# A change to a kernel

A Trainium2 kernel in raw Bass. Each change is traced through the code before it is run; then its result is given, and at the end why.

## The inputs

The reference program's inputs, by name, type and shape:

~~~text
x: float32 [16, 512, 128]
adj: float32 [16, 512, 512]
L0_gnn_weight: float32 [128, 128]
L0_gnn_bias: float32 [128]
L0_ffn_Wr: float32 [128, 8]
L0_ffn_br: float32 [8]
L0_ffn_ln_g: float32 [8, 128]
L0_ffn_ln_b: float32 [8, 128]
L0_ffn_W1: float32 [8, 128, 512]
L0_ffn_b1: float32 [8, 512]
L0_ffn_W2: float32 [8, 512, 128]
L0_ffn_b2: float32 [8, 128]
~~~

## The kernel

This version passes the check below. Parts that the changes do not touch are left out, as marked.

~~~python
import concourse.bass as bass
from concourse import mybir
from contextlib import ExitStack
FP32 = mybir.dt.float32
FP32R = mybir.dt.float32r
BF16 = mybir.dt.bfloat16
I32 = mybir.dt.int32
ALU = mybir.AluOpType
ACT = mybir.ActivationFunctionType
AX = mybir.AxisListType
P = 128
LN_EPS = 1e-5
BIG = 3.0e38
def build(nc, x, adj, gnn_w, gnn_b, wr, br, ln_g, ln_b, w1, b1, w2, b2, out):
    B, N, D = x.shape
    E = wr.shape[1]
    H = w1.shape[2]
    Q = N // P
    HC = H // P
    K = 2
    TOK = B * N
    UNITS = B // 2
    UT = 2 * Q
    J = 4
    TILE = J * P
# ... lines 26 to 30 left out
    BW = HC + 1
    NS = 4
    MAXT = TOK // TILE
    MAGIC = 0x5F3759DF
    ctx = ExitStack()
    with ctx:
        def sb(name, shape, dt=FP32, stack=ctx):
            return stack.enter_context(nc.sbuf_tensor(name, shape, dt))
        def sem(name):
            return ctx.enter_context(nc.semaphore(name))
        sorted_rows = nc.dram_tensor("sorted_rows", [DUMMY + TILE, RW], FP32, kind="Internal").ap()
        result_rows = nc.dram_tensor("result_rows", [TOK * K, D], FP32, kind="Internal").ap()
        ident = sb("ident", [P, P])
        before = sb("before", [P, P], BF16)
        ones = sb("ones", [P, P], BF16)
        ones_row = sb("ones_row", [1, P])
        prefer_low = sb("prefer_low", [P, E])
# ... lines 48 to 52 left out
        br_sb = sb("br_sb", [P, E])
        VR = E * HC + 3 * E
        vecs = sb("vecs", [VR, P])
        vecT = sb("vecT", [P, VR])
# ... lines 57 to 60 left out
        x_all = sb("x_all", [P, B, Q, D])
        w1pack = sb("w1pack", [P, E, 2, H], FP32R)
        w2pack = sb("w2pack", [P, E, 2, HC * D], FP32R)
        bpack = sb("bpack", [P, E, BW])
# ... lines 65 to 68 left out
        def sa(name, shape, dt=FP32):
            return sb(name, shape, dt, part_a)
# ... lines 71 to 73 left out
        gT = [sa(f"gT{g}", [P, N]) for g in range(2)]
        z = [sa(f"z{g}", [P, Q, D]) for g in range(2)]
        zT = [sa(f"zT{g}", [P, N]) for g in range(2)]
        w1raw = [sa(f"w1raw{s}", [P, H]) for s in range(2)]
        w2raw = [sa(f"w2raw{s}", [P, HC, D]) for s in range(2)]
        w1g = sa("w1g", [P, H])
        stats = sa("stats", [P, 2, UT, 6])
        dif, spr, tot, sq, var = (sa(n, [P, 2, UT]) for n in ("dif", "spr", "tot", "sq", "var"))
        arg = sa("arg", [P, 3, UT])
        half_bits = sa("half_bits", [P, 3, UT], I32)
        guess = sa("guess", [P, 3, UT])
        newton_a = sa("newton_a", [P, 3, UT])
# ... lines 86 to 92 stand in the diff
        lg2 = sa("lg2", [P, UT, E])
        top1, top2, gap, key1, key2, e2, den = (
            sa(n, [P, UT]) for n in ("top1", "top2", "gap", "key1", "key2", "e2", "den"))
        eq1, eq2, kk1, kk2, pos = (sa(n, [P, UT, E]) for n in ("eq1", "eq2", "kk1", "kk2", "pos"))
        onehot = sa("onehot", [P, K, UT, E])
        sel = sa("sel", [P, UT, E], BF16)
        place = sa("place", [P, K, UT, E])
        sel_sum = sa("sel_sum", [P, E])
        sel_before = sa("sel_before", [P, E], BF16)
        cnt, nt, one8, t_end, t_start, base_row = (
            sa(n, [1, E]) for n in ("cnt", "nt", "one8", "t_end", "t_start", "base_row"))
        thr = sa("thr", [1, MAXT])
# ... lines 105 to 110 left out
        w1buf = [sb(f"w1buf{s}", [P, 2, H], FP32R) for s in range(2)]
# ... lines 112 to 116 left out
        h = sb("h", [P, HC, TILE])
        h_hi = [sb(f"h_hi{s}", [P, HC, TILE], FP32R) for s in range(2)]
        h_lo = [sb(f"h_lo{s}", [P, HC, TILE], FP32R) for s in range(2)]
        yT = sb("yT", [P, TILE])
        ys = [sb(f"ys{s}", [P, J, D]) for s in range(2)]
        result_row = [sb(f"result_row{s}", [P, J], I32) for s in range(2)]
        y2 = [sb(f"y2_{s}", [P, Q, K * D]) for s in range(NS)]
        fin = [sb(f"fin{s}", [P, Q, D]) for s in range(2)]
        bank = [ctx.enter_context(nc.psum_tensor(f"bank{i}", [P, 512], FP32)) for i in range(8)]
# ... lines 126 to 137 stand in the diff
        psYt = bank[6]
        x_in = [sem(f"x_in{s}") for s in range(2)]
        small_loaded = sem("small_loaded")
        adj_loaded = [sem(f"adj_loaded{g}") for g in range(2)]
        raw_in = [sem(f"raw_in{s}") for s in range(2)]
        pool_const = sem("pool_const")
        dve_const = sem("dve_const")
        vecs_turned = sem("vecs_turned")
        vecT_ready = sem("vecT_ready")
        dummy_written = sem("dummy_written")
        stats_x = sem("stats_x")
        stats_x1 = sem("stats_x1")
        norm = sem("norm")
        z_ready = sem("z_ready")
        xn_ready = sem("xn_ready")
# ... lines 153 to 157 left out
        x1_ready = sem("x1_ready")
        z_turned = sem("z_turned")
        zT_ready = sem("zT_ready")
        l_done = sem("l_done")
        rows_ready = sem("rows_ready")
        route = sem("route")
        exp_ready = sem("exp_ready")
        rank_done = sem("rank_done")
# ... lines 166 to 172 left out
        w1_in = [sem(f"w1_in{s}") for s in range(2)]
# ... lines 174 to 177 left out
        h_done = sem("h_done")
        gelu_done = sem("gelu_done")
        hi_done = sem("hi_done")
        h_split = sem("h_split")
        y_done = sem("y_done")
# ... lines 183 to 191 left out
        NORM = 20
        ROUTE = 24
        POOL_CONST = 7
        DVE_CONST = 12
        def at(u, per, k=0, step=2):
            j, b = u
            return per * b + k if j is None else j * (step * per) + (per * b + k)
        def tat(t, per, k=0):
            return at(t, per, k, NS)
# ... lines 201 to 204 left out
        def unit_slot(u, per):
            j, b = u
            r = per * (b // 2 + 1)
            return r if j is None else j * per + r
        def off(u, d):
            return (u[0], u[1] + d)
        def number(u, step, scale=1, add=0):
            j, b = u
            n = scale * b + add
            return n if j is None else j * (step * scale) + n
        def cut(n, size=1):
            return slice(n, n + size) if isinstance(n, int) else bass.ds(n, size)
        def graph(u, g):
            return cut(number(u, 2, 2, g))
        def real_unit(u):
            return u[0] is not None or 0 <= u[1] < UNITS
        def first(u):
            return u[0] is None and u[1] == 0
        def early(eng, value):
            return value if isinstance(value, int) else eng.snap(eng.to_reg(value))
# ... lines 225 to 242 left out
        def real_tile(t):
            return t[0] is not None or 0 <= t[1] < TILES
# ... lines 245 to 250 left out
        def _(sp):
# ... lines 252 to 297 left out
            def expert_of(t):
                return sp.value_load(tab_e[0:1, cut(number(t, NS))], min_val=0, max_val=E - 1)
            def row_of(t):
                return sp.value_load(tab_row[0:1, cut(number(t, NS))], min_val=0, max_val=DUMMY)
            def load_w(t, e, pack, buf, sems):
                s = t[1] % 2
                sp.dma_start(buf[s][:, :, :].rearrange("p a n -> p (a n)").bitcast(FP32),
                             pack[:, cut(e), :, :].rearrange("p o a n -> p (o a n)").bitcast(FP32)).then_inc(sems[s], 16)
            def load_rows(t, e, row):
                s = t[1] % NS
                sp.dma_start(xt[s][:, :, :].rearrange("p j c -> p (j c)"),
                             sorted_rows[bass.ds(row, TILE), :].rearrange("(p j) c -> p (j c)", j=J)).then_inc(xt_in[s], 16)
                sp.dma_start(bbuf[s][:, :], bpack[:, cut(e), :].rearrange("p o b -> p (o b)")).then_inc(xt_in[s], 16)
            sp.wait_ge(w_lo, 2 * UNITS)
            sp.wait_ge(rows_ready, 9 * UNITS)
            for b in range(2):
                e = expert_of((None, b))
                load_w((None, b), e, w1pack, w1buf, w1_in)
                load_w((None, b), e, w2pack, w2buf, w2_in)
            for u in range(2):
                sp.wait_ge(scattered[u], UNITS // 2 * UT * K * 16)
            sp.wait_ge(dummy_written, 16)
# ... lines 320 to 338 stand in the diff
                    load_w(off(t, 2), e2nd, w2pack, w2buf, w2_in)
            walk_tiles(sp, tile)
            for s in range(2):
                sp.wait_ge(y_scattered[s], (TILES + 1 - s) // 2 * J * 16)
            for s in range(NS):
                sp.dma_start(y2[s][:, :, :], res_g[s]).then_inc(y2_loaded[s], 16)
            with sp.Fori(0, B // NS - 1) as j:
                for s in range(NS):
                    sp.wait_ge(sum2, j * NS + (s + 1))
                    sp.dma_start(y2[s][:, :, :], res_g[bass.ds(j * NS + (s + NS), 1)].rearrange("o p q c -> p (o q) c"))\
                        .then_inc(y2_loaded[s], 16)
        @block.scalar
        def _(act):
            act.dma_start(wg_sb[:, :], gnn_w).then_inc(small_loaded, 16)
            act.dma_start(vecs[0:E * HC, :], b1.rearrange("e (c p) -> (e c) p", p=P)).then_inc(small_loaded, 16)
            for n, v in enumerate((ln_g, ln_b, b2)):
                act.dma_start(vecs[E * HC + n * E:E * HC + (n + 1) * E, :], v).then_inc(small_loaded, 16)
            act.dma_start(bias_row[:, :, :], gnn_b.unsqueeze(0).unsqueeze(0).to_broadcast([1, Q, D])).then_inc(small_loaded, 16)
            act.dma_start(wr_sb[:, :], wr).then_inc(small_loaded, 16)
            act.dma_start(br_sb[:, :], br.partition_broadcast(P)).then_inc(small_loaded, 16)
            def norm_x(u, g):
                p = u[1] % 2
                ready = early(act, at(u, NORM, NORM))
                act.wait_ge(pool_const, 1)
                act.wait_ge(norm, ready)
                if not first(u):
                    used = early(act, at(off(u, -1), 2, g + 1))
                    act.wait_ge(pool_const, 1)
                    act.wait_ge(g_done, used)
# ... lines 368 to 374 stand in the diff
                for r in range(Q):
                    act.wait_ge(adj_turned, at(u, UT, g * Q + r + 1))
                    act.activation(adjT[g][:, r, :], psT[r % 2][:, :], ACT.Copy).then_inc(adjT_ready, 1)
            def copy_gT(u, g):
                if not first(u):
                    act.wait_ge(w_done, at(off(u, -1), 2, g + 1))
                act.wait_ge(g_done, at(u, 2, g + 1))
                act.activation(gT[g][:, :], psG[:, :], ACT.Copy).then_inc(gT_ready, 1)
            def copy_zT(u, g):
# ... lines 384 to 390 stand in the diff
            def weights_hi(u):
                s = u[1] % 2
                e = cut(number(u, 2))
                ready = early(act, unit_slot(u, 32))
                scale = gcol[:, e]
                act.wait_ge(vecT_ready, 1)
                act.wait_ge(raw_in[s], ready)
                if not first(u):
                    used = early(act, at(off(u, -1), 2, 2))
                    act.wait_ge(vecT_ready, 1)
                    act.wait_ge(w_lo, used)
                act.activation(w1g[:, :], w1raw[s][:, :], ACT.Identity, scale=scale).then_inc(w_hi, 1)
                act.activation(w1pack[:, e, 0, :].rearrange("p o h -> p (o h)"), w1raw[s][:, :], ACT.Identity, scale=scale)\
                    .then_inc(w_hi, 1)
                act.activation(w2pack[:, e, 0, :].rearrange("p o h -> p (o h)"),
                               w2raw[s][:, :, :].rearrange("p c d -> p (c d)"), ACT.Copy).then_inc(w_hi, 1)
            def unit(u):
                if real_unit(u):
# ... lines 409 to 431 stand in the diff
                        act.wait_ge(vecT_ready, 1)
# ... lines 433 to 443 stand in the diff
                act.wait_ge(y_done, tat(t, 1, 1))
                act.activation(yT[:, :], psY[:, :], ACT.Identity, bias=bbuf[t[1] % NS][:, HC:HC + 1]).then_inc(yT_ready, 1)
            act.wait_ge(table, 20)
            gelu((None, 0))
            def tile(t):
                if real_tile(off(t, 1)):
                    gelu(off(t, 1))
                copy_yT(t)
            walk_tiles(act, tile)
# ... lines 453 to 463 left out
        def _(pe):
            def turn_adj(u, g):
                pe.wait_ge(adj_loaded[g], at(u, 16, 16))
                for r in range(Q):
                    if not (first(u) and g == 0 and r < 2):
                        pe.wait_ge(adjT_ready, at(u, UT, g * Q + r - 1))
                    for q in range(Q):
                        last = nc.tensor.transpose(psT[r % 2][:, q * P:(q + 1) * P], adj_sb[g][:, q, r * P:(r + 1) * P], ident[:, :])
                    last.then_inc(adj_turned, 1)
            def aggregate(u, g):
# ... lines 474 to 477 left out
                for r in range(Q):
                    last = nc.tensor.matmul(psG[:, :], xn[g][:, r, :], adjT[g][:, r, :], start=(r == 0), stop=(r == Q - 1))
                last.then_inc(g_done, 1)
            def project(u, g):
                if not first(u):
                    pe.wait_ge(x1_ready, at(off(u, -1), 2, g + 1))
                nc.tensor.matmul(psO[g][:, :], ones_row[:, :], bias_row[:, :, :].rearrange("o q d -> o (q d)"), start=True, stop=False)
                pe.wait_ge(gT_ready, at(u, 2, g + 1))
                for q in range(Q):
                    last = nc.tensor.matmul(psO[g][:, q * D:(q + 1) * D], gT[g][:, q * P:(q + 1) * P], wg_sb[:, :],
                                            start=False, stop=(q == Q - 1))
# ... lines 489 to 498 stand in the diff
                if not first(u) and g == 0:
                    pe.wait_ge(route, at(off(u, -1), ROUTE, 2))
                for q in range(Q):
                    last = nc.tensor.matmul(psL[:, g * Q + q, :], zT[g][:, q * P:(q + 1) * P], wr_sb[:, :], start=True, stop=True)
                if g == 1:
                    s = u[1] % 2
                    pe.wait_ge(raw_in[s], unit_slot(u, 32))
                    for c in range(HC):
                        last = nc.tensor.matmul(psB1[:, c:c + 1], w1raw[s][:, c * P:(c + 1) * P], bcol[:, cut(number(u, 2))],
                                                start=True, stop=True)
                last.then_inc(l_done, 1)
            def rank(u):
                pe.wait_ge(route, at(u, ROUTE, 15))
                nc.tensor.matmul(psR[:, :, :], before[:, :], sel[:, :, :], start=True, stop=False)
                nc.tensor.matmul(psR[:, :, :], ones[:, :], sel_before[:, :].unsqueeze(1).to_broadcast([P, UT, E]), start=False, stop=False)
                for t in range(UT - 1):
                    last = nc.tensor.matmul(psR[:, t + 1:UT, :], ones[:, :],
                                            sel[:, t:t + 1, :].to_broadcast([P, UT - 1 - t, E]), start=False, stop=(t == UT - 2))
                last.then_inc(rank_done, 1)
            def unit(u):
                if real_unit(u):
                    aggregate(u, 0)
# ... lines 521 to 538 stand in the diff
            nc.tensor.transpose(psVec, vecs[:, :], ident[0:VR, 0:VR]).then_inc(vecs_turned, 1)
            turn_adj((None, 0), 0)
            pe.wait_ge(vecT_ready, 1)
            walk(pe, unit, 0, UNITS + 2, 2, UNITS - 2)
            pe.wait_ge(route, ROUTE * UNITS)
            nc.tensor.matmul(psCnt, ones[:, :], sel_before[:, :], start=True, stop=True).then_inc(counted, 1)
            def turn_x(t):
                s = t[1] % NS
                pe.wait_ge(xt_in[s], by_slot(t, 32, NS))
                if t[0] is not None or t[1] >= 1:
                    pe.wait_ge(x_split, tat(t, 2))
                for i in range(J):
                    last = nc.tensor.transpose(psX[:, i * P:(i + 1) * P], xt[s][:, i, 0:D], ident[:, :])
# ... lines 552 to 563 left out
            def down(t):
# ... lines 565 to 568 left out
                for c in range(HC):
# ... lines 570 to 573 left out
                    last = nc.tensor.matmul(psY[:, :], lo, h_hi[p][:, c, :], start=False, stop=(c == HC - 1))
                last.then_inc(y_done, 1)
            def turn_y(t):
# ... lines 577 to 579 left out
                for i in range(J):
                    last = nc.tensor.transpose(psYt[:, i * P:(i + 1) * P], yT[:, i * P:(i + 1) * P], ident[:, :])
# ... lines 582 to 597 left out
        def _(dve):
            V = nc.vector
            V.memset(ones[:, :], 1.0).then_inc(dve_const, 1)
            V.memset(ones_row[:, :], 1.0).then_inc(dve_const, 1)
            V.memset(pad_tile[:, :, :], 0.0).then_inc(dve_const, 1)
            dve.wait_ge(dve_const, 3)
            V.memset(pad_tile[:, :, D:D + 1].bitcast(I32), NOWHERE).then_inc(dve_const, 1)
            V.memset(sel_before[:, :], 0.0).then_inc(dve_const, 1)
            V.memset(one8[:, :], 1.0).then_inc(dve_const, 1)
            V.memset(stats[:, :, :, :], 1.0).then_inc(dve_const, 1)
            dve.wait_ge(pool_const, POOL_CONST)
            V.tensor_scalar(region_of[:, :], iota_i[:, 0:E], float(REGION), None, ALU.mult).then_inc(dve_const, 1)
            V.tensor_scalar(prefer_low[:, :], iota_i[:, 0:E], -1.0, float(E), ALU.mult, ALU.add).then_inc(dve_const, 1)
            V.tensor_scalar(thr[:, :], iota_i[0:1, 0:MAXT], float(TILE), None, ALU.mult).then_inc(dve_const, 1)
# ... lines 612 to 723 stand in the diff
                dve.wait_ge(exp_ready, at(u, 1, 1))
                V.tensor_scalar(den[:, :], e2[:, :], 1.0, None, ALU.add).then_inc(route, 1)
                dve.wait_ge(route, r(16))
                V.reciprocal(rows[p][:, :, 0, D + 1], den[:, :]).then_inc(route, 1)
                dve.wait_ge(route, r(17))
                V.tensor_tensor(rows[p][:, :, 1, D + 1], rows[p][:, :, 0, D + 1], e2[:, :], ALU.mult).then_inc(route, 1)
                dve.wait_ge(rank_done, at(u, 1, 1))
                V.tensor_tensor(pos[:, :, :], psR[:, :, :], per_expert(region_of), ALU.add).then_inc(route, 1)
                dve.wait_ge(route, r(19))
                for k in range(K):
                    V.tensor_tensor(place[:, k, :, :], onehot[:, k, :, :], pos[:, :, :], ALU.mult).then_inc(route, 1)
                dve.wait_ge(route, r(21))
                with nc.allow_low_precision(reason="a sum of one whole number below 2^24 and zeros"):
                    V.tensor_reduce(slot[p][:, :, :], place[:, :, :, :], AX.X, ALU.add).then_inc(route, 1)
                V.tensor_reduce(sel_sum[:, :], sel[:, :, :].rearrange("p t e -> p e t"), AX.X, ALU.add).then_inc(route, 1)
                dve.wait_ge(route, r(23))
                V.tensor_tensor(sel_before[:, :], sel_before[:, :], sel_sum[:, :], ALU.add).then_inc(route, 1)
            def weights_lo(u):
                s = u[1] % 2
                e = cut(number(u, 2))
                dve.wait_ge(w_hi, at(u, 3, 3))
                V.tensor_tensor(w1pack[:, e, 1, :].rearrange("p o h -> p (o h)"), w1g[:, :],
                                w1pack[:, e, 0, :].rearrange("p o h -> p (o h)").bitcast(FP32), ALU.subtract).then_inc(w_lo, 1)
# ... lines 747 to 768 stand in the diff
            dve.wait_ge(vecT_ready, 1)
            V.tensor_copy(bpack[:, :, HC], b2col).then_inc(vecT_ready, 1)
            walk(dve, unit, 0, UNITS + 2, 2, UNITS - 2)
            n = [0]
            def step(ins):
                n[0] += 1
                ins.then_inc(table, 1)
                dve.wait_ge(table, n[0])
            te = [1, TILES, E]
            dve.wait_ge(counted, 1)
            step(V.tensor_copy(cnt[:, :], psCnt[0:1, :]))
            step(V.tensor_tensor(base_row[:, :], cnt[:, :], region_of[0:1, :], ALU.add))
# ... lines 781 to 807 left out
            def split_h(t, c):
                p = t[1] % 2
                if c == 0 and (t[0] is not None or t[1] >= 2):
                    dve.wait_ge(y_done, tat(off(t, -1), 1))
                if c < 2:
                    dve.wait_ge(hi_done, tat(t, 2, c + 1))
                else:
                    dve.wait_ge(gelu_done, tat(t, HC, c + 1))
                    V.tensor_copy(h_hi[p][:, c, :], h[:, c, :]).then_inc(h_split, 1)
                    dve.wait_ge(h_split, tat(t, 6, (3, 5)[c - 2]))
                V.tensor_tensor(h_lo[p][:, c, :], h[:, c, :], h_hi[p][:, c, :].bitcast(FP32), ALU.subtract).then_inc(h_split, 1)
            def finish(t):
                s, p = t[1] % NS, t[1] % 2
                if t[0] is not None or t[1] >= 2:
                    dve.wait_ge(y_scattered[p], by_slot(off(t, -2), J * 16, 2))
                V.tensor_copy(result_row[p][:, :], xt[s][:, :, D:D + 1].bitcast(I32).rearrange("p j o -> p (j o)"))\
                    .then_inc(ys_ready, 1)
                dve.wait_ge(y_turned, tat(t, 1, 1))
# ... lines 826 to 842 stand in the diff
                    split_h(off(t, 1), 2)
                    split_h(off(t, 1), 3)
            walk_tiles(dve, tile)
            finish((None, TILES - 1))
            def combine(j, s, g0):
                f = (s + g0) % 2
                xs = x_all[:, cut(s + g0 if j is None else j * NS + (s + g0)), :, :].rearrange("p o q d -> p (o q) d")
                dve.wait_ge(y2_loaded[s], 16 if j is None else j * 16 + 32)
                V.tensor_tensor(xs, xs, y2[s][:, :, 0:D], ALU.add).then_inc(sum1, 1)
                if j is not None or s >= 2:
                    dve.wait_ge(stored[f], s // 2 * 16 if j is None else j * 32 + (s // 2 + 2) * 16)
                dve.wait_ge(sum1, s + 1 if j is None else j * NS + (NS + s + 1))
                V.tensor_tensor(fin[f][:, :, :], xs, y2[s][:, :, D:2 * D], ALU.add).then_inc(sum2, 1)
# ... lines 856 to 861 left out
        def _(pool):
# ... lines 863 to 893 left out
            def send(t):
                p = t[1] % 2
                both_in = early(pool, tat(t, 2, 2))
# ... lines 897 to 921 left out
~~~

## The check

Each version is built for the chip and then run in the instruction-level simulator with its race detector on. The run must end, and the outputs must be finite and agree with the reference within bounds. A version can fail by a data race, a semaphore race, a deadlock, NaN or inf, wrong values, a read of memory that it has not written, or a refusal by the build. The simulator fills memory that was never written with NaN and refuses most reads of bytes that still belong to an earlier tile.

## Change 1, to the kernel above

~~~diff
--- before.py
+++ after.py
@@ -86,7 +86,7 @@
         newton_b = sa("newton_b", [P, 3, UT])
         rstd = [sa(f"rstd{u}", [P, 3, UT]) for u in range(2)]
         mean2 = [sa(f"mean2_{u}", [P, UT]) for u in range(2)]
-        shift1 = [sa(f"shift1_{u}", [P, UT]) for u in range(2)]
+        shift = [sa(f"shift{u}", [P, 2, UT]) for u in range(2)]
         rows = [sa(f"rows{u}", [P, UT, K, RW]) for u in range(2)]
         slot = [sa(f"slot{u}", [P, K, UT], I32) for u in range(2)]
         lg = sa("lg", [P, UT, E])
@@ -126,12 +126,12 @@
         psT = [bank[0], bank[1]]
         psG = bank[2]
         psO = [bank[3], bank[4]]
-        psZ = bank[5]
+        psZ = [bank[5], bank[7]]
         psL = bank[6][:, 0:UT * E].rearrange("p (t e) -> p t e", e=E)
         psB1 = bank[6][:, UT * E:UT * E + HC]
+        psR = bank[6][:, 128:128 + UT * E].rearrange("p (t e) -> p t e", e=E)
+        psCnt = bank[6][:, 256:256 + E]
         psVec = bank[6][:, 384:384 + VR]
-        psR = bank[7][:, 0:UT * E].rearrange("p (t e) -> p t e", e=E)
-        psCnt = bank[7][:, UT * E:UT * E + E]
         psH = [bank[c] for c in range(HC)]
         psX = bank[4]
         psY = bank[5]
@@ -320,19 +320,19 @@
             sp.wait_ge(pads_written, 16 * E)
             for b in range(3):
                 load_rows((None, b), expert_of((None, b)), row_of((None, b)))
+            e = expert_of((None, 2))
+            sp.wait_ge(h_done, HC)
+            load_w((None, 2), e, w1pack, w1buf, w1_in)
             def tile(t):
-                if real_tile(off(t, 2)):
-                    e2nd = expert_of(off(t, 2))
                 if real_tile(off(t, 3)):
                     e3rd, row = expert_of(off(t, 3)), row_of(off(t, 3))
-                if real_tile(off(t, 2)):
-                    sp.wait_ge(h_done, tat(t, HC, HC))
-                    load_w(off(t, 2), e2nd, w1pack, w1buf, w1_in)
-                if real_tile(off(t, 3)):
+                    sp.wait_ge(h_done, tat(t, HC, 2 * HC))
+                    load_w(off(t, 3), e3rd, w1pack, w1buf, w1_in)
                     if t[0] is not None or t[1] >= 1:
                         sp.wait_ge(ys_ready, tat(off(t, -1), 2, 2))
                     load_rows(off(t, 3), e3rd, row)
                 if real_tile(off(t, 2)):
+                    e2nd = expert_of(off(t, 2))
                     used_w2 = early(sp, tat(t, 1, 1))
                     sp.wait_ge(table, 20)
                     sp.wait_ge(y_done, used_w2)
@@ -368,7 +368,20 @@
                 for q in range(Q):
                     t = g * Q + q
                     act.activation(xn[g][:, q, :], x_all[:, graph(u, g), q, :].rearrange("p o d -> p (o d)"), ACT.Identity,
-                                   bias=shift1[p][:, t:t + 1], scale=rstd[p][:, 1, t:t + 1]).then_inc(xn_ready, 1)
+                                   bias=shift[p][:, 1, t:t + 1], scale=rstd[p][:, 1, t:t + 1]).then_inc(xn_ready, 1)
+            def norm_z(u):
+                p = u[1] % 2
+                ready = early(act, at(off(u, 2), NORM, NORM))
+                act.wait_ge(pool_const, 1)
+                act.wait_ge(norm, ready)
+                if not first(u):
+                    used = early(act, at(off(u, -1), 2, 2))
+                    act.wait_ge(pool_const, 1)
+                    act.wait_ge(z_turned, used)
+                for t in range(UT):
+                    g, q = divmod(t, Q)
+                    act.activation(z[g][:, q, :], x_all[:, graph(u, g), q, :].rearrange("p o d -> p (o d)"), ACT.Identity,
+                                   bias=shift[p][:, 0, t:t + 1], scale=rstd[p][:, 0, t:t + 1]).then_inc(z_ready, 1)
             def copy_adjT(u, g):
                 if not first(u):
                     act.wait_ge(g_done, at(off(u, -1), 2, g + 1))
@@ -384,7 +397,7 @@
                 if not first(u):
                     act.wait_ge(l_done, at(off(u, -1), 2, g + 1))
                 act.wait_ge(z_turned, at(u, 2, g + 1))
-                act.activation(zT[g][:, :], psZ[:, :], ACT.Copy).then_inc(zT_ready, 1)
+                act.activation(zT[g][:, :], psZ[g][:, :], ACT.Copy).then_inc(zT_ready, 1)
             def exp_gap(u):
                 act.wait_ge(route, at(u, ROUTE, 10))
                 act.activation(e2[:, :], gap[:, :], ACT.Exp).then_inc(exp_ready, 1)
@@ -409,23 +422,28 @@
                     copy_gT(u, 0)
                     copy_adjT(u, 1)
                     weights_hi(u)
+                if real_unit(off(u, -2)):
+                    exp_gap(off(u, -2))
+                if real_unit(off(u, -1)):
+                    norm_z(off(u, -1))
+                if real_unit(u):
                     copy_gT(u, 1)
                 if real_unit(off(u, 1)):
+                    copy_adjT(off(u, 1), 0)
                     norm_x(off(u, 1), 0)
-                    norm_x(off(u, 1), 1)
                 if real_unit(off(u, -1)):
                     copy_zT(off(u, -1), 0)
                     copy_zT(off(u, -1), 1)
                 if real_unit(off(u, 1)):
-                    copy_adjT(off(u, 1), 0)
-                if real_unit(off(u, -2)):
-                    exp_gap(off(u, -2))
+                    norm_x(off(u, 1), 1)
             norm_x((None, 0), 0)
             norm_x((None, 0), 1)
             copy_adjT((None, 0), 0)
             walk(act, unit, 0, UNITS + 2, 2, UNITS - 2)
             def gelu(t):
                 s, p = t[1] % NS, t[1] % 2
+                if t[0] is not None or t[1] >= 2:
+                    act.wait_ge(y_done, tat(off(t, -1), 1))
                 for c in range(HC):
                     if t[0] is not None or t[1] >= 1:
                         used = early(act, tat(off(t, -1), 6, (1, 2, 4, 6)[c]))
@@ -433,11 +451,9 @@
                         act.wait_ge(h_split, used)
                     act.wait_ge(h_done, tat(t, HC, c + 1))
                     act.activation(h[:, c, :], psH[c][:, :], ACT.Gelu, bias=bbuf[s][:, c:c + 1]).then_inc(gelu_done, 1)
-                    if c < 2:
-                        if t[0] is not None or t[1] >= 2:
-                            act.wait_ge(y_done, tat(off(t, -1), 1))
-                        act.wait_ge(gelu_done, tat(t, HC, c + 1))
-                        act.activation(h_hi[p][:, c, :], h[:, c, :], ACT.Copy).then_inc(hi_done, 1)
+                    if 1 <= c <= 2:
+                        act.wait_ge(gelu_done, tat(t, HC, c))
+                        act.activation(h_hi[p][:, c - 1, :], h[:, c - 1, :], ACT.Copy).then_inc(hi_done, 1)
             def copy_yT(t):
                 if t[0] is not None or t[1] >= 1:
                     act.wait_ge(y_turned, tat(t, 1))
@@ -489,10 +505,10 @@
                 last.then_inc(w_done, 1)
             def turn_z(u, g):
                 pe.wait_ge(z_ready, at(u, UT, Q * (g + 1)))
-                if not (first(u) and g == 0):
-                    pe.wait_ge(zT_ready, at(u, 2, g))
+                if not first(u):
+                    pe.wait_ge(zT_ready, at(off(u, -1), 2, g + 1))
                 for q in range(Q):
-                    last = nc.tensor.transpose(psZ[:, q * P:(q + 1) * P], z[g][:, q, :], ident[:, :])
+                    last = nc.tensor.transpose(psZ[g][:, q * P:(q + 1) * P], z[g][:, q, :], ident[:, :])
                 last.then_inc(z_turned, 1)
             def logits(u, g):
                 pe.wait_ge(zT_ready, at(u, 2, g + 1))
@@ -521,18 +537,17 @@
                     turn_adj(u, 1)
                     project(u, 0)
                     aggregate(u, 1)
-                if real_unit(off(u, -1)):
-                    turn_z(off(u, -1), 0)
-                    turn_z(off(u, -1), 1)
+                if real_unit(off(u, -2)):
+                    rank(off(u, -2))
                 if real_unit(off(u, 1)):
                     turn_adj(off(u, 1), 0)
                 if real_unit(u):
                     project(u, 1)
                 if real_unit(off(u, -1)):
+                    turn_z(off(u, -1), 0)
+                    turn_z(off(u, -1), 1)
                     logits(off(u, -1), 0)
                     logits(off(u, -1), 1)
-                if real_unit(off(u, -2)):
-                    rank(off(u, -2))
             pe.wait_ge(pool_const, POOL_CONST)
             pe.wait_ge(dve_const, 4)
             pe.wait_ge(small_loaded, SMALL)
@@ -612,112 +627,145 @@
             V.tensor_copy(tnum[:, :], iota_i[0:1, 0:TILES]).then_inc(dve_const, 1)
             V.tensor_scalar(tnum8[:, :], iota_i[0:1, 0:TILES], float(TILE), float(-DUMMY), ALU.mult, ALU.add).then_inc(dve_const, 1)
             dve.wait_ge(dve_const, DVE_CONST)
-            def norms(n):
+            def stats_of_x(n):
                 p = n[1] % 2
-                late = off(n, -2)
-                if real_unit(n):
-                    dve.wait_ge(x_in[p], unit_slot(n, 16))
-                    if n[0] is not None or n[1] >= 1:
-                        seen = early(dve, at(off(n, -1), NORM, NORM))
-                        dve.wait_ge(dve_const, DVE_CONST)
-                        dve.wait_ge(norm, seen)
-                    for t in range(UT):
-                        V.bn_stats(stats[:, 1, t, :], x_all[:, graph(n, t // Q), t % Q, :].rearrange("p o d -> p (o d)"))\
-                            .then_inc(stats_x, 1)
-                if real_unit(late):
-                    both_in = early(dve, at(late, 2, 2))
+                dve.wait_ge(x_in[p], unit_slot(n, 16))
+                if n[0] is not None or n[1] >= 1:
+                    seen = early(dve, at(off(n, -1), NORM, NORM))
                     dve.wait_ge(dve_const, DVE_CONST)
-                    dve.wait_ge(x1_ready, both_in)
-                    for t in range(UT):
-                        V.bn_stats(stats[:, 0, t, :], x_all[:, graph(late, t // Q), t % Q, :].rearrange("p o d -> p (o d)"))\
-                            .then_inc(stats_x1, 1)
-                    dve.wait_ge(stats_x1, at(late, UT, UT))
-                if real_unit(n):
-                    dve.wait_ge(stats_x, at(n, UT, UT))
+                    dve.wait_ge(norm, seen)
+                for t in range(UT):
+                    V.bn_stats(stats[:, 1, t, :], x_all[:, graph(n, t // Q), t % Q, :].rearrange("p o d -> p (o d)"))\
+                        .then_inc(stats_x, 1)
+            def stats_of_x1(u):
+                both_in = early(dve, at(u, 2, 2))
+                dve.wait_ge(dve_const, DVE_CONST)
+                dve.wait_ge(x1_ready, both_in)
+                for t in range(UT):
+                    V.bn_stats(stats[:, 0, t, :], x_all[:, graph(u, t // Q), t % Q, :].rearrange("p o d -> p (o d)"))\
+                        .then_inc(stats_x1, 1)
+            def per_tile(ap):
+                return ap[:, :].unsqueeze(2).to_broadcast([P, UT, E])
+            def per_expert(ap):
+                return ap[:, :].unsqueeze(1).to_broadcast([P, UT, E])
+            def norms_and_choice(n, norms, choice):
+                p = n[1] % 2
+                u = off(n, -3)
                 r = lambda k: at(n, NORM, k)
-                V.tensor_tensor(dif[:, :, :], stats[:, :, :, 1], stats[:, :, :, 4], ALU.subtract).then_inc(norm, 1)
-                V.tensor_tensor(spr[:, :, :], stats[:, :, :, 2], stats[:, :, :, 5], ALU.add).then_inc(norm, 1)
-                V.tensor_tensor(tot[:, :, :], stats[:, :, :, 1], stats[:, :, :, 4], ALU.add).then_inc(norm, 1)
-                dve.wait_ge(norm, r(1))
-                V.scalar_tensor_tensor(sq[:, :, :], dif[:, :, :], 0.25, dif[:, :, :], ALU.mult, ALU.mult).then_inc(norm, 1)
-                dve.wait_ge(norm, r(4))
-                V.scalar_tensor_tensor(var[:, :, :], spr[:, :, :], 1.0 / D, sq[:, :, :], ALU.mult, ALU.add).then_inc(norm, 1)
-                dve.wait_ge(norm, r(5))
-                V.tensor_scalar(arg[:, 0:2, :], var[:, :, :], LN_EPS, None, ALU.add).then_inc(norm, 1)
-                dve.wait_ge(norm, r(6))
-                V.scalar_tensor_tensor(arg[:, 2, :], arg[:, 0, :], LN_EPS, var[:, 0, :], ALU.mult, ALU.add).then_inc(norm, 1)
-                dve.wait_ge(norm, r(7))
-                V.tensor_scalar(half_bits[:, :, :], arg[:, :, :].bitcast(I32), 1, None, ALU.logical_shift_right).then_inc(norm, 1)
-                dve.wait_ge(norm, r(8))
-                V.tensor_scalar(guess[:, :, :].bitcast(I32), half_bits[:, :, :], -1.0, float(MAGIC), ALU.mult, ALU.add).then_inc(norm, 1)
-                for k in range(3):
-                    dve.wait_ge(norm, r(9 + 3 * k))
+                c = lambda k: at(u, ROUTE, k)
+                if norms:
+                    if real_unit(off(n, -2)):
+                        dve.wait_ge(stats_x1, at(off(n, -2), UT, UT))
+                    if real_unit(n):
+                        dve.wait_ge(stats_x, at(n, UT, UT))
+                    V.tensor_tensor(dif[:, :, :], stats[:, :, :, 1], stats[:, :, :, 4], ALU.subtract).then_inc(norm, 1)
+                    V.tensor_tensor(spr[:, :, :], stats[:, :, :, 2], stats[:, :, :, 5], ALU.add).then_inc(norm, 1)
+                    V.tensor_tensor(tot[:, :, :], stats[:, :, :, 1], stats[:, :, :, 4], ALU.add).then_inc(norm, 1)
+                if choice:
+                    e = cut(number(u, 2))
+                    dve.wait_ge(l_done, at(u, 2, 2))
+                    V.tensor_tensor(lg[:, :, :], psL[:, :, :], per_expert(br_sb), ALU.add).then_inc(route, 1)
+                    V.tensor_tensor(bpack[:, e, 0:HC].rearrange("p o c -> p (o c)"), psB1,
+                                    vecT[:, cut(number(u, 2, HC), HC)], ALU.add).then_inc(route, 1)
+                if norms:
+                    dve.wait_ge(norm, r(1))
+                    V.scalar_tensor_tensor(sq[:, :, :], dif[:, :, :], 0.25, dif[:, :, :], ALU.mult, ALU.mult).then_inc(norm, 1)
+                if choice:
+                    dve.wait_ge(route, c(1))
+                    V.tensor_reduce(top1[:, :], lg[:, :, :], AX.X, ALU.max).then_inc(route, 1)
+                if norms:
+                    dve.wait_ge(norm, r(4))
+                    V.scalar_tensor_tensor(var[:, :, :], spr[:, :, :], 1.0 / D, sq[:, :, :], ALU.mult, ALU.add).then_inc(norm, 1)
+                if choice:
+                    dve.wait_ge(route, c(3))
+                    V.tensor_tensor(eq1[:, :, :], lg[:, :, :], per_tile(top1), ALU.is_equal).then_inc(route, 1)
+                if norms:
+                    dve.wait_ge(norm, r(5))
+                    V.tensor_scalar(arg[:, 0:2, :], var[:, :, :], LN_EPS, None, ALU.add).then_inc(norm, 1)
+                if choice:
+                    dve.wait_ge(route, c(4))
+                    V.tensor_tensor(kk1[:, :, :], eq1[:, :, :], per_expert(prefer_low), ALU.mult).then_inc(route, 1)
+                if norms:
+                    dve.wait_ge(norm, r(6))
+                    V.scalar_tensor_tensor(arg[:, 2, :], arg[:, 0, :], LN_EPS, var[:, 0, :], ALU.mult, ALU.add).then_inc(norm, 1)
+                if choice:
+                    dve.wait_ge(route, c(5))
+                    V.tensor_reduce(key1[:, :], kk1[:, :, :], AX.X, ALU.max).then_inc(route, 1)
+                if norms:
+                    dve.wait_ge(norm, r(7))
+                    V.tensor_scalar(half_bits[:, :, :], arg[:, :, :].bitcast(I32), 1, None, ALU.logical_shift_right).then_inc(norm, 1)
+                if choice:
+                    dve.wait_ge(route, c(6))
+                    V.tensor_tensor(onehot[:, 0, :, :], kk1[:, :, :], per_tile(key1), ALU.is_equal).then_inc(route, 1)
+                if norms:
+                    dve.wait_ge(norm, r(8))
+                    V.tensor_scalar(guess[:, :, :].bitcast(I32), half_bits[:, :, :], -1.0, float(MAGIC), ALU.mult, ALU.add).then_inc(norm, 1)
+                if choice:
+                    dve.wait_ge(route, c(7))
+                    V.scalar_tensor_tensor(lg2[:, :, :], onehot[:, 0, :, :], -BIG, lg[:, :, :], ALU.mult, ALU.add).then_inc(route, 1)
+                if norms:
+                    dve.wait_ge(norm, r(9))
                     V.tensor_tensor(newton_a[:, :, :], arg[:, :, :], guess[:, :, :], ALU.mult).then_inc(norm, 1)
-                    dve.wait_ge(norm, r(10 + 3 * k))
+                if choice:
+                    dve.wait_ge(route, c(8))
+                    V.tensor_reduce(top2[:, :], lg2[:, :, :], AX.X, ALU.max).then_inc(route, 1)
+                if norms:
+                    dve.wait_ge(norm, r(10))
                     V.scalar_tensor_tensor(newton_b[:, :, :], newton_a[:, :, :], -0.5, guess[:, :, :], ALU.mult, ALU.mult).then_inc(norm, 1)
-                    dve.wait_ge(norm, r(11 + 3 * k))
-                    to = rstd[p] if k == 2 else guess
-                    V.scalar_tensor_tensor(to[:, :, :], newton_b[:, :, :], 1.5, guess[:, :, :], ALU.add, ALU.mult).then_inc(norm, 1)
-                V.tensor_scalar(mean2[p][:, :], tot[:, 0, :], 0.5, None, ALU.mult).then_inc(norm, 1)
-                dve.wait_ge(norm, r(18))
-                V.scalar_tensor_tensor(shift1[p][:, :], tot[:, 1, :], -0.5, rstd[p][:, 1, :], ALU.mult, ALU.mult).then_inc(norm, 1)
+                if choice:
+                    dve.wait_ge(route, c(9))
+                    V.tensor_tensor(gap[:, :], top2[:, :], top1[:, :], ALU.subtract).then_inc(route, 1)
+                    V.tensor_tensor(eq2[:, :, :], lg2[:, :, :], per_tile(top2), ALU.is_equal).then_inc(route, 1)
+                if norms:
+                    dve.wait_ge(norm, r(11))
+                    V.scalar_tensor_tensor(guess[:, :, :], newton_b[:, :, :], 1.5, guess[:, :, :], ALU.add, ALU.mult).then_inc(norm, 1)
+                if choice:
+                    dve.wait_ge(route, c(11))
+                    V.tensor_tensor(kk2[:, :, :], eq2[:, :, :], per_expert(prefer_low), ALU.mult).then_inc(route, 1)
+                if norms:
+                    dve.wait_ge(norm, r(12))
+                    V.tensor_tensor(newton_a[:, :, :], arg[:, :, :], guess[:, :, :], ALU.mult).then_inc(norm, 1)
+                if choice:
+                    dve.wait_ge(route, c(12))
+                    V.tensor_reduce(key2[:, :], kk2[:, :, :], AX.X, ALU.max).then_inc(route, 1)
+                if norms:
+                    dve.wait_ge(norm, r(13))
+                    V.scalar_tensor_tensor(newton_b[:, :, :], newton_a[:, :, :], -0.5, guess[:, :, :], ALU.mult, ALU.mult).then_inc(norm, 1)
+                if choice:
+                    dve.wait_ge(route, c(13))
+                    V.tensor_tensor(onehot[:, 1, :, :], kk2[:, :, :], per_tile(key2), ALU.is_equal).then_inc(route, 1)
+                if norms:
+                    dve.wait_ge(norm, r(14))
+                    V.scalar_tensor_tensor(guess[:, :, :], newton_b[:, :, :], 1.5, guess[:, :, :], ALU.add, ALU.mult).then_inc(norm, 1)
+                if choice:
+                    dve.wait_ge(route, c(14))
+                    V.tensor_tensor(sel[:, :, :], onehot[:, 0, :, :], onehot[:, 1, :, :], ALU.add).then_inc(route, 1)
+                if norms:
+                    dve.wait_ge(norm, r(15))
+                    V.tensor_tensor(newton_a[:, :, :], arg[:, :, :], guess[:, :, :], ALU.mult).then_inc(norm, 1)
+                if norms:
+                    dve.wait_ge(norm, r(16))
+                    V.scalar_tensor_tensor(newton_b[:, :, :], newton_a[:, :, :], -0.5, guess[:, :, :], ALU.mult, ALU.mult).then_inc(norm, 1)
+                if norms:
+                    dve.wait_ge(norm, r(17))
+                    V.scalar_tensor_tensor(rstd[p][:, :, :], newton_b[:, :, :], 1.5, guess[:, :, :], ALU.add, ALU.mult).then_inc(norm, 1)
+                if norms:
+                    V.tensor_scalar(mean2[p][:, :], tot[:, 0, :], 0.5, None, ALU.mult).then_inc(norm, 1)
+                    dve.wait_ge(norm, r(18))
+                    V.scalar_tensor_tensor(shift[p][:, :, :], tot[:, :, :], -0.5, rstd[p][:, 0:2, :], ALU.mult, ALU.mult).then_inc(norm, 1)
             def residual(u, g):
                 dve.wait_ge(w_done, at(u, 2, g + 1))
                 xs = x_all[:, graph(u, g), :, :].rearrange("p o q d -> p (o q d)")
                 V.tensor_tensor(xs, psO[g][:, :], xs, ALU.add).then_inc(x1_ready, 1)
-            def make_z(u):
+            def make_rows(u):
                 p = u[1] % 2
                 dve.wait_ge(norm, at(off(u, 2), NORM, NORM - 1))
-                if not first(u):
-                    dve.wait_ge(z_turned, at(off(u, -1), 2, 2))
-                for t in range(UT):
-                    g, q = divmod(t, Q)
-                    V.tensor_scalar(z[g][:, q, :], x_all[:, graph(u, g), q, :].rearrange("p o d -> p (o d)"),
-                                    mean2[p][:, t:t + 1], rstd[p][:, 0, t:t + 1], ALU.subtract, ALU.mult).then_inc(z_ready, 1)
-            def make_rows(u):
-                p = u[1] % 2
                 dve.wait_ge(rows_free, at(u, 1, 1))
                 for t in range(UT):
                     V.tensor_scalar(rows[p][:, t, :, 0:D], x_all[:, graph(u, t // Q), t % Q, :].to_broadcast([P, K, D]),
                                     mean2[p][:, t:t + 1], rstd[p][:, 2, t:t + 1], ALU.subtract, ALU.mult).then_inc(rows_ready, 1)
                 idx = rows[p][:, :, :, D:D + 1].bitcast(I32)
                 V.tensor_scalar(idx, idx, 4.0 * N * K, None, ALU.add).then_inc(rows_ready, 1)
-            def per_tile(ap):
-                return ap[:, :].unsqueeze(2).to_broadcast([P, UT, E])
-            def per_expert(ap):
-                return ap[:, :].unsqueeze(1).to_broadcast([P, UT, E])
-            def choose(u):
-                r = lambda k: at(u, ROUTE, k)
-                e = cut(number(u, 2))
-                dve.wait_ge(l_done, at(u, 2, 2))
-                V.tensor_tensor(lg[:, :, :], psL[:, :, :], per_expert(br_sb), ALU.add).then_inc(route, 1)
-                V.tensor_tensor(bpack[:, e, 0:HC].rearrange("p o c -> p (o c)"), psB1,
-                                vecT[:, cut(number(u, 2, HC), HC)], ALU.add).then_inc(route, 1)
-                dve.wait_ge(route, r(1))
-                V.tensor_reduce(top1[:, :], lg[:, :, :], AX.X, ALU.max).then_inc(route, 1)
-                dve.wait_ge(route, r(3))
-                V.tensor_tensor(eq1[:, :, :], lg[:, :, :], per_tile(top1), ALU.is_equal).then_inc(route, 1)
-                dve.wait_ge(route, r(4))
-                V.tensor_tensor(kk1[:, :, :], eq1[:, :, :], per_expert(prefer_low), ALU.mult).then_inc(route, 1)
-                dve.wait_ge(route, r(5))
-                V.tensor_reduce(key1[:, :], kk1[:, :, :], AX.X, ALU.max).then_inc(route, 1)
-                dve.wait_ge(route, r(6))
-                V.tensor_tensor(onehot[:, 0, :, :], kk1[:, :, :], per_tile(key1), ALU.is_equal).then_inc(route, 1)
-                dve.wait_ge(route, r(7))
-                V.scalar_tensor_tensor(lg2[:, :, :], onehot[:, 0, :, :], -BIG, lg[:, :, :], ALU.mult, ALU.add).then_inc(route, 1)
-                dve.wait_ge(route, r(8))
-                V.tensor_reduce(top2[:, :], lg2[:, :, :], AX.X, ALU.max).then_inc(route, 1)
-                dve.wait_ge(route, r(9))
-                V.tensor_tensor(gap[:, :], top2[:, :], top1[:, :], ALU.subtract).then_inc(route, 1)
-                V.tensor_tensor(eq2[:, :, :], lg2[:, :, :], per_tile(top2), ALU.is_equal).then_inc(route, 1)
-                dve.wait_ge(route, r(11))
-                V.tensor_tensor(kk2[:, :, :], eq2[:, :, :], per_expert(prefer_low), ALU.mult).then_inc(route, 1)
-                dve.wait_ge(route, r(12))
-                V.tensor_reduce(key2[:, :], kk2[:, :, :], AX.X, ALU.max).then_inc(route, 1)
-                dve.wait_ge(route, r(13))
-                V.tensor_tensor(onehot[:, 1, :, :], kk2[:, :, :], per_tile(key2), ALU.is_equal).then_inc(route, 1)
-                dve.wait_ge(route, r(14))
-                V.tensor_tensor(sel[:, :, :], onehot[:, 0, :, :], onehot[:, 1, :, :], ALU.add).then_inc(route, 1)
             def assign(u):
                 p = u[1] % 2
                 r = lambda k: at(u, ROUTE, k)
@@ -747,22 +795,22 @@
                 V.tensor_tensor(w2pack[:, e, 1, :].rearrange("p o h -> p (o h)"), w2raw[s][:, :, :].rearrange("p c d -> p (c d)"),
                                 w2pack[:, e, 0, :].rearrange("p o h -> p (o h)").bitcast(FP32), ALU.subtract).then_inc(w_lo, 1)
             def unit(u):
+                if real_unit(off(u, 1)):
+                    stats_of_x(off(u, 1))
                 if real_unit(off(u, -1)):
                     residual(off(u, -1), 1)
-                if u[0] is not None or u[1] <= UNITS:
-                    norms(off(u, 1))
-                if real_unit(off(u, -1)):
-                    make_z(off(u, -1))
+                    stats_of_x1(off(u, -1))
+                norms_and_choice(off(u, 1), u[0] is not None or u[1] <= UNITS, real_unit(off(u, -2)))
                 if real_unit(off(u, -2)):
-                    choose(off(u, -2))
+                    make_rows(off(u, -2))
                 if real_unit(u):
                     residual(u, 0)
                 if real_unit(off(u, -2)):
-                    make_rows(off(u, -2))
                     assign(off(u, -2))
                 if real_unit(u):
                     weights_lo(u)
-            norms((None, 0))
+            stats_of_x((None, 0))
+            norms_and_choice((None, 0), True, False)
             dve.wait_ge(small_loaded, SMALL)
             dve.wait_ge(vecs_turned, 1)
             V.tensor_copy(vecT[:, :], psVec).then_inc(vecT_ready, 1)
@@ -826,17 +874,17 @@
                 V.tensor_tensor(ys[p][:, :, :], psYt[:, :].rearrange("p (j d) -> p j d", j=J),
                                 xt[s][:, :, D + 1:D + 2].to_broadcast([P, J, D]), ALU.mult).then_inc(ys_ready, 1)
             split_x((None, 0))
-            for c in range(2):
-                split_h((None, 0), c)
+            split_h((None, 0), 0)
             split_x((None, 1))
-            for c in range(2, HC):
+            for c in range(1, HC):
                 split_h((None, 0), c)
             def tile(t):
                 if real_tile(off(t, 1)):
                     split_h(off(t, 1), 0)
-                    split_h(off(t, 1), 1)
                 if real_tile(off(t, 2)):
                     split_x(off(t, 2))
+                if real_tile(off(t, 1)):
+                    split_h(off(t, 1), 1)
                 if t[0] is not None or t[1] >= 1:
                     finish(off(t, -1))
                 if real_tile(off(t, 1)):
~~~

### Trace

1. Hunks in order.
- `shift1` [P,UT] becomes `shift` [P,2,UT].
- PSUM: `psZ` = banks 5, 7. `psR` (columns 128..) and `psCnt` (256..) move to bank 6, beside `psL`, `psB1`, `psVec`.
- SP: `w1` is fetched three tiles ahead, with tile 2 in a prologue; `h_done`.
- ACT: new `norm_z` writes `z`; `unit` reordered; the `y_done` wait is hoisted in `gelu`; `h_hi` copies lag one chunk.
- PE: `turn_z` uses `psZ[g]`; `rank` moves ahead of `turn_adj`, `project`, `logits`.
- DVE: `norms` splits into stats and `norms_and_choice`; `make_z` is removed; `unit` and `tile` reordered.

2. Counts. `norm`: 3+1+1+1+1+1+1 = 9, nine Newton steps give 18, `mean2` 19, `shift` 20 = NORM. `route`: `lg` 1, `bpack` 2, on to `gap` 10, `sel` 15; `assign` adds 9, giving 24 = ROUTE. `norm_z` gives UT increments of `z_ready`, as `make_z` did.

3. Schedule for trip u, for units that are real.
- PE: agg(u,0), turn_adj(u,1), project(u,0), agg(u,1), rank(u-2), turn_adj(u+1,0), project(u,1), turn_z(u-1), logits(u-1).
- DVE: stats_x(u+1), residual(u-1,1), stats_x1(u-1), norms(u+1) with choice(u-2), make_rows(u-2), residual(u,0), assign(u-2), weights_lo(u).
- ACT: copy_gT(u,0), copy_adjT(u,1), weights_hi(u), exp_gap(u-2), norm_z(u-1), copy_gT(u,1), copy_adjT(u+1,0), norm_x(u+1,0), copy_zT(u-1), norm_x(u+1,1).

Is there a cycle? rank(u-2) needs choice(u-2), which needs logits(u-2) and project(u-1,1), both from PE trip u-1. norm_z(u-1) needs norms(u+1), also free of PE trip u. copy_adjT(u+1,0) follows copy_gT(u,1), which of PE trip u needs only agg(u,1). weights_hi(u) needs weights_lo(u-1) of the prior trip. No cycle forms.

4. Bank 6, bytes. With UNITS = E = 8 (unit index used as expert), Q = 4, UT = 8: `psL` 0..64, `psB1` 64..68, `psR` 128..192, `psCnt` 256..264. The columns are disjoint. `rank` opens with `start=True` and finishes its group before `logits` in PE order, so no open group loses its bits. The Trainium skill, PSUM page, states that `first_mm` clears bits and leaves data, so `psR` survives the `logits` starts.

5. Bank 6, engines. The same page states that two engines on one bank and quadrant collide even at disjoint columns.
- rank(u-2) writes after `route >= 24(u-2)+15`. That includes the `psL` and `psB1` reads (1, 2) of choice(u-2), since `sel` comes after them through waits. The prior `pos` read, assign(u-3), is increment 24(u-3)+19, which is below that value. Closed.
- `pos` of assign(u-2) reads `psR` after `dve.wait_ge(rank_done, at(u, 1, 1))`. Which PE write to bank 6 comes next? logits(u-1,0), in the same PE trip. Its waits are `zT_ready` and `pe.wait_ge(route, at(off(u, -1), ROUTE, 2))`, i.e. 24(u-2)+2. The `pos` read is increment 24(u-2)+19, so that wait does not cover it.
- Is there an indirect chain? Take u = 2. logits(1,0) waits for `route >= 2` and for copy_zT(1,0). That copy needs turn_z(1), which needs norm_z(1), which needs `norm` up to norms(3), issued on DVE before assign(0). project(2,1) waits on `x1_ready` from residual(1,1), also earlier. ACT's weights_hi(2) waits for weights_lo(1), from DVE trip 1. norm_x(3,0) needs norms(3) again. Nothing on PE's path waits for assign(0).
- In the other direction, assign(0) waits on `exp_ready`, `rank_done` and `route`; residual(2,0) before it waits on `w_done` of project(2,0). None of these follows logits(1).
- So the VectorE read `psR[:, :, :]` and the TensorE writes `psL[:, g * Q + q, :]` and `psB1` are on bank 6, all 128 partitions, with no order either way. In the old code `psR` sat alone in bank 7. This holds for u = 2..8; at u = 9 no logits run.

6. End of part A. `psCnt` is written after `route >= ROUTE * UNITS`, past the last `pos` read. `psVec` is read before `vecT_ready`, which PE awaits before the walk. Both are ordered.

7. `psZ[g]`. turn_z(u,g) waits for `zT_ready` at 2(u-1)+g+1, the previous copy out of the same bank. For u = 1, g = 1 that is 2 = copy_zT(0,1). Banks 5 and 7 each have one reader, and bank 7 has no other part A user now.

8. `norm_z`.
- `shift[p][:,0]` = -0.5·tot·rstd0, so x·rstd − mean·rstd matches the old `(x − mean)·rstd`.
- norm_z(u) waits for norm 20(u+3), the end of norms(u+2), which has the same parity and holds stats of x1(u). The `x_all` reads follow the residual through `stats_x1`.
- The write to `z` is guarded by `z_turned`.
- `rstd[p]` and `shift[p]` are rewritten by norms(u+4) in DVE trip u+3. Choice(u+1) there waits for `l_done` of logits(u+1), which follows turn_z(u+1), norm_z(u+1), and norm_z(u) completions counted in `z_ready`. For norms(9) in trip 8, the overwritten readers on ACT are norm_z(5) and norm_x(7), covered by `l_done`(6) and `w_done`(7,1).
- make_rows(u) uses `mean2[p]` from norms(u+2), issued one trip earlier. Norms(u+3) writes the other parity, so the values are intact.

9. `stats` hazards. stats_of_x(n) waits for all of norms(n-1). stats_of_x1(u-1) in trip u overwrites `stats[:,0]`, read by norms(u). For u ≤ 6 the wait in stats_of_x(u+1) covers it. At u = 7, 8 stats_of_x is skipped, but `residual(u-1,1)` waits for `w_done`: at u = 8, project(7,1) follows norm_x(7), which gives norms(7) only. It also follows rank(5), giving route 24·5+15, issued in trip 7 after the `stats` reads of norms(8) had been partly awaited (`norm` r(4) precedes it). Covered. The old code skipped that wait in the same trips.

10. `gap` and `e2`. exp_gap(u-2) waits for route +10. The next `gap` write follows assign's `exp_ready` wait. The `e2` rewrite follows route of the next unit. Ordered.

11. SP `w1`. The prologue loads tile 2 into slot 0 after `h_done >= 4`, when tile 0's up-projection is done. tile(t) loads t+3 into slot (t+1)%2 after 4t+8, when tile t+1 is done: t = 0 gives slot 1 at 8. PE's tile order is left out, so whether up(t+1) depends on later SP work cannot be read. The rows for t+1 and t+2 are already issued by then.

12. `gelu`. `hi_done` still rises twice per tile, at c = 1 for chunk 0 and c = 2 for chunk 1. The hoisted wait `tat(off(t,-1),1)` = t−1 covers down(t−2), the PE reader of `h_hi[p]`. Gelu c waits for `h_split` of tile t−1 only. DVE's split_h(t+1,1) now follows split_x(t+2), with the `h_split` order 1, 2, 3..6 unchanged. No fault appears in the printed lines.

13. Weighing. The only fault found is step 5: the `pos` read of `psR` and the `logits` writes share bank 6 with no semaphore between them, first at u = 2. The order is missing on every schedule, though the columns are disjoint, so the outcome depends on the detector treating conflicts by bank. The check lists bank conflicts as data races. The forecast is a data race on PSUM bank 6; a pass is possible if the two accesses are judged only by bytes or by overlap in time.

Verdict before the run: it fails with a data race (chance of passing: 30 in 100).

### Result

The version failed with a data race.

~~~text
PsumBankConflict: PSUM bank conflict (core 0): PE WRITE(bank6) and the earlier DVE READ(bank6) both use PSUM bank 6, partitions 0-31, and nothing orders them: the earlier instruction is DVE instruction #179 and engine PE is only synchronized with DVE instructions through #165.
Prior Instruction I-4143 : DVE TensorTensor wait:S[rank_done]>=R[DVE_tmp_4060] out=[dt.float32@pos_set:[[64, 128], [1, 64]]] in=[dt.float32@bank6_set+128:[[512, 128], [1, 64]], dt.float32@region_of_set:[[8, 128], [0, 8], [1, 8]]] op=AluOpType.add  update:S[route]++1
Current Instruction I-2538 :  PE Matmult wait:S[route]>=R[PE_tmp_2535] out=[dt.float32@bank6_set:[[512, 128], [1, 8]]] in=[dt.float32@wr_sb_set:[[8, 128], [1, 8]], dt.float32@zT0_set:[[512, 128], [1, 128]]] start_tensor_calc=True stop_tensor_calc=True tile_size=(128, 128) tile_position=(0, 0) 
~~~

## Trying a fix

Step 5 found this fault. DVE #179 (I-4143) is the `pos` read of `psR` at `bank6_set+128`; PE I-2538 is a `logits` matmul into `psL`, synchronized with DVE only through #165. The `route` wait must cover increment 19 of the previous unit, which also protects `psB1`.

~~~diff
--- before.py
+++ after.py
@@ -514,5 +514,5 @@
                 pe.wait_ge(zT_ready, at(u, 2, g + 1))
                 if not first(u) and g == 0:
-                    pe.wait_ge(route, at(off(u, -1), ROUTE, 2))
+                    pe.wait_ge(route, at(off(u, -1), ROUTE, 19))
                 for q in range(Q):
                     last = nc.tensor.matmul(psL[:, g * Q + q, :], zT[g][:, q * P:(q + 1) * P], wr_sb[:, :], start=True, stop=True)
~~~

Increment 19 is the `pos` read itself, and later `route` increments wait for it, so both `logits` calls and the `psB1` matmuls follow the read. The stronger wait adds no visible cycle: assign(u-2) needs rank(u-2), project(u,0) and exp_gap(u-2), all issued ahead of what needs logits(u-1). Left-out `rows_free` handling, another hidden race in part B and the changed rounding of `z` remain risks, smaller than the evidence for the repair. Chance of passing: 80 in 100.

The patched version passed the check.

The pass confirms that waiting for increment 19 removes the reported conflict and that no cycle arises; the patched version was not run on a chip. The patch cures the fault. It gives up the overlap of `logits` with the previous unit's `pos` read and with the DVE work between `shift` and that read; `norm_z`, which `logits` needs through `turn_z` and `copy_zT`, already waits for `shift`. Another place to mend would be a bank for `psR` apart from `psL` and `psB1`. The change leaves no bank free for that: `psR` would share a bank with another view, or other views would have to share one, and the accesses in the shared bank would then need ordering against each other. The change's other hunks ran only together, so none is proven alone.

## Why change 1 failed

The deciding rule, from the Trainium skill's PSUM page, is that engines must be ordered per bank and quadrant, not per address. Before the change `psR` lay in bank 7, where the next PE write, the next unit's `rank`, waited past the `pos` read; the `logits` wait had only the `psL` and `psB1` readers to cover. A chip would be harmed whenever the two accesses overlap: an error status and wrong reads.

The trace in hindsight. Step 5 decided it. Three sentences are wrong, and none changes the verdict. Step 5 says that `psR` sat alone in bank 7 in the old code; `psCnt` lay there too, but PE writes it only after the walk, past the last `pos` read. Step 13 says the check lists bank conflicts as data races; the check as printed does not name them, and only the result shows it. Step 9 calls the `stats` reads partly awaited; the wait for `norm` r(4) covers all three of them. The result settles the doubt of step 13: the detector judges by bank and by missing order, so disjoint columns do not excuse the pair. Step 4 inferred UNITS = E = 8, Q = 4 and UT = 8; the access patterns in the message fit E = 8 and UT·E = 64. Step 11 left open the PE tile order, which is not printed; the patched version keeps those SP lines and passed. The trace named no second fault, and the run of the patched version showed none.

To carry over. When a PSUM view moves into a bank that other views already use, list every engine's access to that whole bank and check that semaphores order each pair of accesses from different engines that touch the same quadrant. Disjoint columns give no protection, and a wait written for the old tenants may fall short of the new reader's increment.
